# A change to a kernel

A Trainium2 kernel in raw Bass. Each change is traced through the code before it is run; then its result is given, and at the end why.

## The inputs

The reference program's inputs, by name, type and shape:

~~~text
x: float32 [50000, 256]
src: int32 [12500]
dst: int32 [12500]
L0_gnn_W: float32 [256, 8, 32]
L0_gnn_att_src: float32 [8, 32]
L0_gnn_att_dst: float32 [8, 32]
L0_gnn_bias: float32 [256]
L1_gnn_thetas: float32 [3, 256, 256]
L1_gnn_phis: float32 [3, 256, 256]
L1_gnn_gammas: float32 [3, 256]
L1_gnn_betas: float32 [3, 256]
~~~

## The kernel

This version passes the check below. Parts that the changes do not touch are left out, as marked.

~~~python
from contextlib import ExitStack
import struct
import concourse.bass as bass
from concourse import mybir
from concourse.alu_op_type import AluOpType as ALU
ACT = mybir.ActivationFunctionType
AX = mybir.AxisListType
F32 = mybir.dt.float32
I32 = mybir.dt.int32
P = 128
N = 50000
E = 12500
D = 256
H = 8
HD = D // H
L = 3
G = 4
SUP = G * P
NS = -(-E // SUP)
EP = NS * SUP
NC = EP // P
EPS = 1e-5
SLOPE = 0.2
BIG = 1e30
SKIP = 65536
ZERO_SLOT = EP - 1
assert E < EP and EP < P * P and N < SKIP
MID = 25000
UP = 24872
DOWN = 57895
PAD_ID = 57384
PAD_KEY = struct.unpack("<f", struct.pack("<I", ((PAD_ID - UP) << 16) | PAD_ID))[0]
IDP = 125
IDC = E // IDP
assert IDP * IDC == E and MID - UP >= 128 and DOWN - N < SKIP // 2 + DOWN
NB = P // H
BQ = EP // NB
assert NB * BQ == EP
# ... lines 39 to 45 stand in the diff
assert ROOT * ROOT == D
def gnn(nc, x, src, dst, w, att_src, att_dst, bias, theta_t, phi_t, gammas, betas, out):
    ctx = ExitStack()
    with ctx:
        def sem(name):
            return ctx.enter_context(nc.semaphore(name))
        def sb(name, shape, dt=F32):
            return ctx.enter_context(nc.sbuf_tensor(name, shape, dt))
        same_dram = nc.dram_tensor("same", (EP,), F32).ap()
        next_dram = nc.dram_tensor("next_same", (EP,), F32).ap()
        neg_dram = nc.dram_tensor("not_same", (EP,), F32).ap()
        end_dram = nc.dram_tensor("last_of", (EP,), F32).ap()
        slot_dram = nc.dram_tensor("slot_of", (P * (-(-N // P)), 1), I32).ap()
        score_dram = nc.dram_tensor("scores", (H, EP), F32).ap()
        alpha_dram = nc.dram_tensor("alphas", (H, EP), F32).ap()
        xd_dram = nc.dram_tensor("x_dst", (EP, D), F32).ap()
        x1_dram = nc.dram_tensor("x1", (N, D), F32).ap()
# ... lines 63 to 69 stand in the diff
            return arena[0:rows, lo:lo + n]
        ident = sb("ident", [P, P])
        shift_down = sb("shift_down", [P, P])
# ... lines 73 to 79 stand in the diff
        w_sb = sb("w_sb", [P, 2, D])
        v_att = sb("v_att", [P, 2, 2, H])
        gb = sb("gb", [P, 2, L, 2])
        eps_b = sb("eps_b", [P, 1])
        idx = sb("idx", [P, 6, NC], I32)
        slot_of_pos = sb("slot_of_pos", [P, NC], I32)
        slot = sb("slot", [P, NC], I32)
        D_DST, S_SRC, D_SRC, S_DST, D_END, S_END = range(6)
        ps = ctx.enter_context(nc.psum_tensor("ps", [P, 8, 512], F32))
        bank = [ps[:, i, :] for i in range(8)]
        s_const = sem("const")
        s_key_pad = sem("key_pad")
        s_ids = sem("ids")
        s_params = sem("params")
        s_bias = sem("bias")
        s_signs = sem("signs")
        s_sign_col = sem("sign_col")
        s_keys = sem("keys")
        s_sort = sem("sort")
        s_sort_turned = sem("sort_turned")
        s_decoded = sem("decoded")
        s_edge_cols = sem("edge_cols")
        s_masks = sem("masks")
        s_masks_stored = sem("masks_stored")
        s_lists = sem("lists")
        s_lists_turned = sem("lists_turned")
        s_idx = sem("idx")
        s_weights = sem("weights")
        s_theta = sem("theta")
        s_phi = sem("phi")
        s_slot_init = sem("slot_init")
# ... lines 111 to 113 left out
        s_pre_x = [sem(f"pre_x_{b}") for b in range(PRE_RING)]
# ... lines 115 to 121 left out
        s_pre_stored = [sem(f"pre_stored_{b}") for b in range(PRE_RING)]
        s_row_got = [sem("row_got_0"), sem("row_got_1")]
        s_row_turned = sem("row_turned")
        s_row_kept = sem("row_kept")
        s_xd_stored = [sem("xd_stored_0"), sem("xd_stored_1")]
        s_logits = sem("logits")
        s_score = sem("score")
        s_score_stored = [sem("score_stored_0"), sem("score_stored_1")]
        s_h_done = sem("h_done")
# ... lines 131 to 134 left out
        s_soft = sem("soft")
        s_soft_flags = sem("soft_flags")
# ... lines 137 to 143 left out
        s_num = sem("num")
        s_num_turned = sem("num_turned")
# ... lines 146 to 158 left out
        s_conv_kept = sem("conv_kept")
        s_near_kept = sem("near_kept")
        s_far_got = [sem(f"far_got_{b}") for b in range(3)]
        s_far_done = sem("far_done")
        s_near_done = sem("near_done")
        s_conv_scan = sem("conv_scan")
        s_conv_summed = sem("conv_summed")
        s_conv_ends = sem("conv_ends")
        s_conv_squared = sem("conv_squared")
        s_agg_turned = sem("agg_turned")
        s_agg_kept = sem("agg_kept")
        s_agg_stored = [sem("agg_stored_0"), sem("agg_stored_1")]
        s_agg_ready = sem("agg_ready")
        s_bn_steps = sem("bn_steps")
        s_bn_std = sem("bn_std")
        s_bn_var = sem("bn_var")
        s_bn_ready = sem("bn_ready")
        s_c_steps = sem("c_steps")
        s_c_turned = sem("c_turned")
        s_state = sem("state")
        s_state_c = sem("state_c")
        s_fin_rows = sem("fin_rows")
        s_fin_x = [sem("fin_x_0"), sem("fin_x_1")]
        s_fin_sum = sem("fin_sum")
        s_fin_put = [sem("fin_put_0"), sem("fin_put_1")]
        s_fin_done = sem("fin_done")
        s_dense_x = [sem(f"dense_x_{b}") for b in range(DENSE_RING)]
        s_dense_y = sem("dense_y")
        s_dense_squares = sem("dense_squares")
        s_dense_std = sem("dense_std")
        s_dense_newton = sem("dense_newton")
# ... lines 190 to 229 stand in the diff
        carry_col = sb("carry_col", [P, 2])
        MR = 3
# ... lines 232 to 238 stand in the diff
        inv1 = sb("inv1", [P, 2, G])
        step1 = sb("step1", [P, G])
        shift1 = sb("shift1", [P, 2, G])
        RC = 3
        conv_in = part_of(0, 6144).rearrange("p (b a g f) -> p b a g f", b=RC, a=2, g=G)
        far_t = part_of(6144, 2048).rearrange("p (b j q) -> p b j q", b=2, j=2)
        near_t = part_of(8192, 2048).rearrange("p (b j q) -> p b j q", b=2, j=2)
        agg_rows = part_of(10240, 2048).rearrange("p (b g f) -> p b g f", b=2, g=G)
# ... lines 247 to 255 stand in the diff
        bn_scale = sb("bn_scale", [P, 2])
        bn_shift = sb("bn_shift", [P, 2])
        y_tile = part_of(0, DENSE_RING * PR * D).rearrange("p (b r f) -> p b r f", b=DENSE_RING, r=PR)
        fin_x = part_of(10240, 2048).rearrange("p (b g f) -> p b g f", b=2, g=G)
        fin_rows = part_of(12288, 2048).rearrange("p (b g f) -> p b g f", b=2, g=G)
        fin_t = part_of(14336, 2048).rearrange("p (b j q) -> p b j q", b=2, j=2)
        unused = part_of(16384, PR * D).rearrange("p (r f) -> p r f", r=PR)
        c_rows = part_of(18944, D)
        cvec = sb("cvec", [P, 2])
        cmean = sb("cmean", [P, 2])
        cmat = part_of(19200, P)
        msq = sb("msq", [P, DENSE_RING, PR])
        def in_steps(stages, count):
            for s in range(count + max(lag for lag, _ in stages)):
                for lag, f in stages:
                    if 0 <= s - lag < count:
                        f(s - lag)
        def node_rows(g):
            if g == PG:
                return slice(PG * P * PR, N), PTAIL, 1
            return slice(g * P * PR, (g + 1) * P * PR), P, PR
        def setup_pool(pl):
            pl.memset(sort_buf[0], PAD_KEY).then_inc(s_key_pad, 1)
            pl.memset(ident[:, :], 0.0).then_inc(s_const, 1)
            pl.memset(signs[:, :, :], 1.0).then_inc(s_const, 1)
            pl.wait_ge(s_const, 2)
            pl.affine_select(out=ident[:, :], in_=ident[:, :], compare_op=ALU.not_equal, fill=1.0, base=0,
                             pattern=[[-1, P]], channel_multiplier=1).then_inc(s_const, 1)
            def flip(k, period, lo, hi):
                pl.memset(signs[:, k, :].rearrange("p (a b) -> p a b", b=period)[:, :, lo:hi], -1.0).then_inc(s_signs, 1)
            flip(0, 2, 1, 2)
# ... lines 287 to 293 left out
            pl.memset(slot_fill, ZERO_SLOT).then_inc(s_const, 1)
# ... lines 295 to 307 left out
        def setup_sync(sp):
            for k, ids in enumerate((dst, src)):
                sp.dma_start(ids_i[0:IDP, k, :], ids[0:E].rearrange("(p q) -> p q", q=IDC)).then_inc(s_ids, 16)
            sp.dma_start(rbias[:, :], bias.partition_broadcast(P)).then_inc(s_bias, 16)
            sp.dma_start(w_sb[:, :, :], w.rearrange("(k p) n -> p k n", p=P)).then_inc(s_params, 16)
            sp.dma_start(att[:, 0, :], att_src.partition_broadcast(P)).then_inc(s_params, 16)
            sp.dma_start(att[:, 1, :], att_dst.partition_broadcast(P)).then_inc(s_params, 16)
# ... lines 315 to 319 left out
            sp.dma_start(slot_dram.rearrange("(p r) c -> p (r c)", p=P), slot_fill).then_inc(s_slot_init, 16)
        PARAMS = 6 * 16
        def keys_dve(v):
# ... lines 323 to 330 left out
            i, f, m, top, ti = (a[0:IDP, :, :] for a in (ids_i, ids_f, id_sel, id_top, id_top_i))
# ... lines 332 to 338 left out
            keys = sort_buf[0].bitcast(I32).rearrange("p (k q) -> p k q", k=2)
            for k in range(2):
                s(v.tensor_tensor(keys[0:IDP, k, 0:IDC], ti[:, k, :], i[:, 1 - k, :], ALU.bitwise_or))
        turned_keys = [bank[5][:, 0:2 * P], bank[6][:, 0:2 * P]]
        def sort_dve(v):
# ... lines 344 to 349 left out
            def flip_free(k):
                nonlocal n
                a = sort_buf[cur].rearrange("p (l q) -> p l q", l=2)
                v.tensor_tensor(a, a, signs[:, k, :].unsqueeze(1).to_broadcast([P, 2, P]), ALU.mult).then_inc(s_sort, 1)
                n += 1
                done()
            def flip_partition(k):
                nonlocal n
                v.tensor_scalar(sort_buf[cur], sort_buf[cur], sign_col[:, k:k + 1], None, ALU.mult).then_inc(s_sort, 1)
                n += 1
                done()
            def exchange(source, bit):
                nonlocal n, cur
                a = source.rearrange("p (x t b) -> p x t b", t=2, b=1 << bit)
                o = sort_buf[1 - cur].rearrange("p (x t b) -> p x t b", t=2, b=1 << bit)
# ... lines 365 to 369 left out
            def exchange_turned(source, bit):
                nonlocal n, cur
                a = source.rearrange("p (x t b) -> p x t b", t=2, b=1 << bit)
                c = sort_buf[cur].rearrange("p (x t b) -> p x t b", t=2, b=1 << bit)
                o = sort_buf[1 - cur].rearrange("p (x t b) -> p x t b", t=2, b=1 << bit)
# ... lines 375 to 383 left out
            for k in range(1, 7):
                for bit in range(k - 1, -1, -1):
                    exchange(sort_buf[cur], bit)
# ... lines 387 to 392 left out
            for bit in range(6, -1, -1):
                exchange(sort_buf[cur], bit)
            for k in range(8, 15):
# ... lines 396 to 399 left out
                for bit in range(k - 9, -1, -1):
                    exchange(sort_buf[cur], bit)
# ... lines 402 to 404 left out
                for bit in range(5, -1, -1):
                    exchange(sort_buf[cur], bit)
# ... lines 407 to 424 left out
        def sort_pe(pe):
            pe.wait_ge(s_const, 3)
            pe.wait_ge(s_signs, SIGNS)
            for c, k in enumerate((0, 2, 3, 4, 5, 6, 7, 8)):
                pe.transpose(bank[7][:, c:c + 1], signs[0:1, k, :], ident[0:1, 0:1]).then_inc(s_sign_col, 1)
            for i, (n, cur) in enumerate(SORT_MARKS):
                pe.wait_ge(s_sort, n)
                for k in range(2):
                    pe.transpose(turned_keys[i % 2][:, k * P:(k + 1) * P], sort_buf[cur][:, k * P:(k + 1) * P], ident[:, :]).then_inc(s_sort_turned, 1)
        def lists_dve(v):
            keys = sort_buf[SORTED].bitcast(I32)
# ... lines 436 to 441 left out
            s(v.tensor_scalar(low_i, keys, 0xFFFF, None, ALU.bitwise_and))
            s(v.tensor_scalar(top_i, keys, 16, 0xFFFF, ALU.logical_shift_right, ALU.bitwise_and))
            s(v.tensor_copy(low_f.rearrange("p k q -> p (k q)"), low_i))
            s(v.tensor_copy(top_f, top_i))
            s(v.tensor_scalar(top_sel, top_f, float(SKIP // 2), None, ALU.is_ge))
            s(v.tensor_scalar(top_add, top_f, -2.0, float(DOWN - UP), ALU.mult, ALU.add))
            s(v.tensor_tensor(top_add, top_add, top_sel, ALU.mult))
            s(v.scalar_tensor_tensor(ext[:, :, 1:P + 1], top_f.rearrange("p (k q) -> p k q", k=2), float(UP + 1),
                                     top_add.rearrange("p (k q) -> p k q", k=2), ALU.add, ALU.add))
            v.wait_ge(s_edge_cols, 2)
            s(v.tensor_copy(ext[:, :, 0], bank[7][:, 8:10]))
            s(v.tensor_copy(ext[:, :, P + 1], bank[7][:, 10:12]))
            s(v.tensor_tensor(cont, ext[:, :, 1:P + 2], ext[:, :, 0:P + 1], ALU.is_equal))
            v.scalar_tensor_tensor(end_id, cont[:, :, 1:P + 1], float(SKIP), ext[:, :, 1:P + 1], ALU.mult, ALU.add).then_inc(s_lists, 1)
            v.tensor_scalar(s_mask[:, 0, :], cont[:, 1, 0:P], BIG, -BIG, ALU.mult, ALU.add).then_inc(s_masks, 1)
            v.tensor_scalar(s_mask[:, 1, :], cont[:, 1, 1:P + 1], -1.0, 1.0, ALU.mult, ALU.add).then_inc(s_masks, 1)
            v.wait_ge(s_lists_turned, 6)
            quad = bank[0].rearrange("p (i q) -> p i q", q=P)
            v.tensor_scalar(idx[:, D_DST:S_SRC + 1, :], quad[:, 0:2, 0:NC], -1.0, float(N - 1), ALU.add, ALU.min).then_inc(s_idx, 1)
            v.tensor_scalar(idx[:, D_SRC:S_DST + 1, :], quad[:, 2:4, 0:NC], float(N - 1), None, ALU.min).then_inc(s_idx, 1)
            v.tensor_scalar(idx[:, D_END:S_END + 1, :], bank[1].rearrange("p (i q) -> p i q", q=P)[:, 0:2, 0:NC], -1.0, None, ALU.add).then_inc(s_idx, 1)
        def lists_pe(pe):
            pe.wait_ge(s_const, CONST)
            pe.wait_ge(s_decoded, 8)
            pe.matmul(bank[7][:, 8:10], shift_down[:, :], ext[:, :, P], start=True, stop=True).then_inc(s_edge_cols, 1)
            pe.matmul(bank[7][:, 10:12], shift_up[:, :], ext[:, :, 1], start=True, stop=True).then_inc(s_edge_cols, 1)
            for k in range(2):
                pe.transpose(bank[0][:, k * P:(k + 1) * P], ext[:, k, 1:P + 1], ident[:, :]).then_inc(s_lists_turned, 1)
            for k in range(2):
                pe.transpose(bank[0][:, (2 + k) * P:(3 + k) * P], low_f[:, k, :], ident[:, :]).then_inc(s_lists_turned, 1)
            pe.wait_ge(s_lists, 1)
            for k in range(2):
                pe.transpose(bank[1][:, k * P:(k + 1) * P], end_id[:, k, :], ident[:, :]).then_inc(s_lists_turned, 1)
        def lists_sync(sp):
# ... lines 476 to 478 left out
            put(same_dram, cont[0:NC, 0, 0:P])
            put(next_dram, cont[0:NC, 0, 1:P + 1])
            sp.wait_ge(s_masks, 2)
            put(neg_dram, s_mask[0:NC, 0, :])
            put(end_dram, s_mask[0:NC, 1, :])
            sp.wait_ge(s_masks_stored, 64)
        def soft_masks_sync(sp):
# ... lines 486 to 488 left out
            for flat, tile in ((same_dram, sm), (next_dram, nx)):
                for h in range(H):
                    sp.dma_start(tile[h * NB:(h + 1) * NB, :], flat.rearrange("(b q) -> b q", q=BQ)).then_inc(s_soft_in, 16)
        def weights_dve(v):
# ... lines 493 to 499 left out
            for a in range(2):
                for k in range(2):
                    s(v.tensor_tensor(watt, w_sb[:, k, :], att[:, a, :], ALU.mult))
                    s(v.tensor_reduce(v_att[:, a, k, :], watt.rearrange("p (h d) -> p h d", h=H), AX.X, ALU.add))
        def slots_pool(pl):
            pl.wait_ge(s_idx, 3)
            pl.wait_ge(s_slot_init, 16)
            for c in range(NC):
                pl.indirect_dma_start(slot_dram[:, :], bass.IndirectOffsetOnAxis(ap=idx[:, S_END, c:c + 1], axis=0),
                                      slot_of_pos[:, c:c + 1], None, bounds_check=N - 1, oob_is_err=False).then_inc(s_slot_put, 16)
# ... lines 510 to 513 left out
        def pre_load(a, g):
            rows, p, r = node_rows(g)
            b, u = g % PRE_RING, g // PRE_RING
            if u:
                a.wait_ge(s_pre_stored[b], 16 * u)
            a.dma_start(pre[0:p, b, 0:r, :], x[rows, :].rearrange("(p r) f -> p r f", r=r)).then_inc(s_pre_x[b], 16)
        def pre_store(a, g):
            rows, p, r = node_rows(g)
            b = g % PRE_RING
            a.wait_ge(s_pre_normed, g + 1)
            a.dma_start(x1_dram[rows, :].rearrange("(p r) f -> p r f", r=r), pre[0:p, b, 0:r, :]).then_inc(s_pre_stored[b], 16)
# ... lines 525 to 528 left out
        def pre_stats(v, g):
            rows, p, r = node_rows(g)
            b, u, e = g % PRE_RING, g // PRE_RING, g % 2
# ... lines 532 to 550 left out
        def pre_finish(v, g):
            rows, p, r = node_rows(g)
            b, e = g % PRE_RING, g % 2
            i, d, var = inv[0:p, b, 0:r], step[0:p, 0:r], mv[0:p, e, 0:r, 1]
            v.wait_ge(s_pre_std, g + 1)
            if g >= PRE_RING:
                v.wait_ge(s_pre_normed, g - PRE_RING + 1)
# ... lines 558 to 565 left out
            v.scalar_tensor_tensor(shift[0:p, b, 0:r], mv[0:p, e, 0:r, 0], -1.0, i, ALU.mult, ALU.mult).then_inc(s_pre_shift, 1)
            v.wait_ge(s_pre_shift, g + 1)
        def pre_norm(a, g):
            rows, p, r = node_rows(g)
            b = g % PRE_RING
            a.wait_ge(s_pre_shift, g + 1)
            for n in range(r):
                o = pre[0:p, b, n, :]
                m = a.activation(o, o, ACT.Identity, scale=inv[0:p, b, n:n + 1], bias=shift[0:p, b, n:n + 1])
            m.then_inc(s_pre_normed, 1)
        def gat_pool(pl):
            pl.wait_ge(s_idx, 3)
            for t in range(NS):
                par = t % 2
                if t > 1:
                    pl.wait_ge(s_row_turned, 4 * (t - 1))
                    pl.wait_ge(s_xd_stored[par], 16 * (t // 2))
# ... lines 583 to 586 left out
        def gat_pe(pe):
# ... lines 588 to 598 left out
            def products(t):
# ... lines 600 to 606 left out
                m.then_inc(s_logits, 1)
                for j in range(2):
                    if t:
                        pe.wait_ge(s_h_kept, 2 * t - 1 + j)
                    for k in range(2):
                        m = pe.matmul(bank[5 + j], w_sb[:, k, j * P:(j + 1) * P], turned[:, par, 0, k, :], start=(k == 0), stop=(k == 1))
                    m.then_inc(s_h_done, 1)
            in_steps([(0, turn), (1, products)], NS)
        def gat_keep(a, t):
            par = t % 2
            if t > 1:
                a.wait_ge(s_logits, t - 1)
                a.wait_ge(s_h_done, 2 * (t - 1))
            for n in range(4):
                a.wait_ge(s_row_turned, 4 * t + n + 1)
                a.activation(turned[:, par, 1 - n // 2, n % 2, :], bank[n], ACT.Copy).then_inc(s_row_kept, 1)
        def gat_keep_h(a, t):
            for j in range(2):
                a.wait_ge(s_h_done, 2 * t + j + 1)
                a.activation(h_big[:, t, j, :], bank[5 + j], ACT.Identity, bias=bias_t[:, j:j + 1]).then_inc(s_h_kept, 1)
        def gat_score(v, t):
            par = t % 2
            v.wait_ge(s_logits, t + 1)
            if t > 1:
                v.wait_ge(s_score_stored[par], 16 * (t // 2))
            v.tensor_copy(score[:, par, :], bank[4][0:H, :]).then_inc(s_score, 1)
        def xd_store(sp, t):
            sp.wait_ge(s_row_got[t % 2], 128 * (t // 2 + 1))
            sp.dma_start(xd_dram[t * SUP:(t + 1) * SUP, :].rearrange("(g p) f -> p g f", p=P), rows_in[:, t % 2, 1, :, :]).then_inc(s_xd_stored[t % 2], 16)
        def score_store(sp, t):
            sp.wait_ge(s_score, t + 1)
# ... lines 638 to 643 stand in the diff
            v.tensor_reduce(soft_col[:, 3:4], nx, AX.X, ALU.min).then_inc(s_soft_flags, 1)
            v.wait_ge(s_soft_flags, 4)
            v.tensor_scalar(soft_col[:, 0:2], soft_col[:, 2:4], BIG, -BIG, ALU.mult, ALU.add).then_inc(s_soft_flags, 1)
            v.wait_ge(s_soft_flags, 5)
        def soft_flags_pe(pe):
            pe.wait_ge(s_soft_flags, 5)
            for k in range(4):
                pe.transpose(bank[7][0:1, k * P:(k + 1) * P], soft_col[:, k:k + 1], ident[:, :]).then_inc(s_soft_rows, 1)
        def soft_rows_dve(v):
            v.wait_ge(s_soft_rows, 4)
            v.tensor_copy(soft_row[:, :, :], bank[7][0:1, :].rearrange("p (k q) -> p k q", k=4)).then_inc(s_soft_flags, 1)
            v.wait_ge(s_soft_flags, 6)
# ... lines 656 to 661 stand in the diff
            v.tensor_tensor_scan(bw[:, ::-1], gate_n[:, ::-1], value[:, ::-1], first[1], fold, step_no).then_inc(s_soft, 1)
        def soft_carry_pe(pe, at, rows_before, cols_before):
            pe.wait_ge(s_soft, at + 2)
            pe.transpose(bank[7][0:1, 0:P], fw[:, BQ - 1:BQ], ident[:, :]).then_inc(s_soft_rows, 1)
            pe.transpose(bank[7][0:1, P:2 * P], bw[:, 0:1], ident[:, :]).then_inc(s_soft_rows, 1)
            pe.wait_ge(s_soft, at + 4)
            pe.transpose(bank[7][:, 256:257], carry_row[:, 0, 0:P], ident[0:1, 0:1]).then_inc(s_soft_cols, 1)
            pe.transpose(bank[7][:, 257:258], carry_row[:, 1, 1:P + 1], ident[0:1, 0:1]).then_inc(s_soft_cols, 1)
        def soft_carry_dve(v, at, rows_before, cols_before, fold, merge, gate):
            v.wait_ge(s_soft_rows, rows_before + 2)
            v.tensor_tensor_scan(carry_row[:, 0, 1:P + 1], soft_row[:, gate, :], bank[7][0:1, 0:P], 0.0, fold, merge).then_inc(s_soft, 1)
            v.tensor_tensor_scan(carry_row[:, 1, 0:P][:, ::-1], soft_row[:, gate + 1, :][:, ::-1], bank[7][0:1, P:2 * P][:, ::-1],
                                 0.0, fold, merge).then_inc(s_soft, 1)
        def soft_cols_dve(v, at, cols_before):
            v.wait_ge(s_soft_cols, cols_before + 2)
            v.tensor_copy(carry_col[:, :], bank[7][:, 256:258]).then_inc(s_soft, 1)
            v.wait_ge(s_soft, at + 5)
        def soft_max_1(v):
            v.wait_ge(s_scores_in, 16)
            v.scalar_tensor_tensor(sc, sc, SLOPE, sc, ALU.mult, ALU.max).then_inc(s_leaky, 1)
            v.wait_ge(s_leaky, 1)
            soft_scans(v, ALU.max, ALU.add, neg_s, neg_n, sc, (-BIG, -BIG))
        def soft_max_2(v):
            soft_carry_dve(v, 0, 4, 0, ALU.add, ALU.max, 0)
        def soft_max_3(v):
            soft_cols_dve(v, 0, 0)
            soft_scans(v, ALU.max, ALU.add, neg_s, neg_n, sc, (carry_col[:, 0:1], carry_col[:, 1:2]))
            v.wait_ge(s_soft, 7)
            v.tensor_tensor(fw, fw, bw, ALU.max).then_inc(s_soft, 1)
            v.wait_ge(s_soft, 8)
            v.tensor_tensor(sc, sc, fw, ALU.subtract).then_inc(s_soft, 1)
        def soft_exp_act(a):
            a.wait_ge(s_soft, 9)
            a.activation(sc, sc, ACT.Exp).then_inc(s_soft_exp, 1)
        def soft_sum_1(v):
            v.wait_ge(s_soft_exp, 1)
            v.wait_ge(s_soft, 9)
            soft_scans(v, ALU.add, ALU.mult, sm, nx, sc, (0.0, 0.0))
        def soft_sum_2(v):
            soft_carry_dve(v, 9, 6, 2, ALU.mult, ALU.add, 2)
        def soft_sum_3(v):
            soft_cols_dve(v, 9, 2)
            soft_scans(v, ALU.add, ALU.mult, sm, nx, sc, (carry_col[:, 0:1], carry_col[:, 1:2]))
            v.wait_ge(s_soft, 16)
            v.tensor_tensor(fw, fw, sc, ALU.subtract).then_inc(s_soft, 1)
            v.wait_ge(s_soft, 17)
            v.scalar_tensor_tensor(fw, fw, 1e-16, bw, ALU.add, ALU.add).then_inc(s_soft, 1)
            v.wait_ge(s_soft, 18)
            v.reciprocal(bw, fw).then_inc(s_soft, 1)
            v.wait_ge(s_soft, 19)
            v.tensor_tensor(sc, sc, bw, ALU.mult).then_inc(s_alpha, 1)
        def alpha_sync(sp):
            sp.wait_ge(s_alpha, 1)
            sp.dma_start(alpha_dram.rearrange("h (b q) -> (h b) q", q=BQ), sc).then_inc(s_alpha_stored, 16)
            sp.wait_ge(s_alpha_stored, 16)
            for par in range(2):
                sp.wait_ge(s_xd_stored[par], 16 * (NS // 2 + 1 - par))
        def msg_load(sp, t):
            b = t % MR
            if t == 0:
                sp.wait_ge(s_logits, NS)
                sp.wait_ge(s_h_done, 2 * NS)
            if t >= MR:
                sp.wait_ge(s_num, 2 * (t - MR) + 2)
            for j in range(2):
                sp.dma_start(al[:, b, j, :], alpha_dram[4 * j:4 * j + 4, t * SUP:(t + 1) * SUP].unsqueeze(1).to_broadcast([4, HD, SUP])).then_inc(s_msg_in[b], 16)
            sp.dma_start(same_b[:, b, :], same_dram[t * SUP:(t + 1) * SUP].partition_broadcast(P)).then_inc(s_msg_in[b], 16)
            if t >= MR:
                sp.wait_ge(s_x1_sum, t - MR + 1)
            sp.dma_start(xd[:, b, :, :], xd_dram[t * SUP:(t + 1) * SUP, :].rearrange("(g p) f -> p g f", p=P)).then_inc(s_msg_in[b], 16)
        MSG_IN = 4 * 16
        def msg_dve(v):
            v.wait_ge(s_h_kept, 2 * NS)
            def sums(t):
                par, b = t % 2, t % MR
                v.wait_ge(s_msg_in[b], MSG_IN * (t // MR + 1))
                v.tensor_tensor(al[:, b, :, :], al[:, b, :, :], h_big[:, t, :, :], ALU.mult).then_inc(s_msg, 1)
                v.wait_ge(s_msg, t + 1)
                if t > 1:
# ... lines 741 to 746 stand in the diff
            def rows(t):
                par = t % 2
                v.wait_ge(s_num_turned, t + 1)
                v.scalar_tensor_tensor(x1_big[:, t, :, :], ps[:, 2 * par:2 * par + 2, :].rearrange("p b (s f) -> p (b s) f", f=D), 0.0,
                                       xd[:, t % MR, :, :], ALU.max, ALU.add).then_inc(s_x1_sum, 1)
                v.wait_ge(s_x1_sum, t + 1)
                for n in range(G):
                    m = v.bn_stats(stat1[:, par, n, :], x1_big[:, t, n, :])
                m.then_inc(s_x1_stat, 1)
                v.wait_ge(s_x1_stat, t + 1)
                if t > 1:
                    v.wait_ge(s_x1_std, t - 1)
                for n in range(G):
                    m = v.bn_aggr(mv1[:, par, n, :], stat1[:, par, n, :])
                m.then_inc(s_x1_mv, 1)
            def finish(t):
                par = t % 2
                i, d, var = inv1[:, par, :], step1[:, :], mv1[:, par, :, 1]
                v.wait_ge(s_x1_std, t + 1)
                if t > 1:
                    v.wait_ge(s_x1_normed, t - 1)
                v.reciprocal(i, std1[:, par, :]).then_inc(s_x1_newton, 1)
                v.wait_ge(s_x1_newton, 4 * t + 1)
                v.scalar_tensor_tensor(d, i, -0.5, i, ALU.mult, ALU.mult).then_inc(s_x1_newton, 1)
                v.wait_ge(s_x1_newton, 4 * t + 2)
                v.scalar_tensor_tensor(d, var, EPS, d, ALU.add, ALU.mult).then_inc(s_x1_newton, 1)
                v.wait_ge(s_x1_newton, 4 * t + 3)
                v.scalar_tensor_tensor(i, d, 1.5, i, ALU.add, ALU.mult).then_inc(s_x1_newton, 1)
                v.wait_ge(s_x1_newton, 4 * t + 4)
                v.scalar_tensor_tensor(shift1[:, par, :], mv1[:, par, :, 0], -1.0, i, ALU.mult, ALU.mult).then_inc(s_x1_shift, 1)
                v.wait_ge(s_x1_shift, t + 1)
            in_steps([(2, finish), (0, sums), (1, rows)], NS)
        def msg_pe(pe):
            pe.wait_ge(s_h_kept, 2 * NS)
            def turn(t):
# ... lines 782 to 785 left out
                for g in range(G):
                    for j in range(2):
                        m = pe.transpose(bank[2 * par + g // 2][:, (g % 2) * D + j * P:(g % 2) * D + (j + 1) * P],
                                         num[:, par, j, g * P:(g + 1) * P], ident[:, :])
                m.then_inc(s_num_turned, 1)
# ... lines 791 to 803 left out
                    m = a.activation(o, o, ACT.Identity, scale=inv1[:, par, n:n + 1], bias=shift1[:, par, n:n + 1])
                m.then_inc(s_x1_normed, 1)
            in_steps([(0, stds), (1, normed)], NS)
        def x1_pool(pl):
            for b in range(PRE_RING):
                pl.wait_ge(s_pre_stored[b], 16 * len(range(b, PG + 1, PRE_RING)))
            for t in range(NS):
                pl.wait_ge(s_x1_normed, t + 1)
                for g in range(G):
                    pl.indirect_dma_start(x1_dram[:, :], bass.IndirectOffsetOnAxis(ap=idx[:, D_END, t * G + g:t * G + g + 1], axis=0),
                                          x1_big[:, t, g, :], None, bounds_check=N - 1, oob_is_err=False).then_inc(s_x1_put, 16)
            pl.wait_ge(s_x1_put, 16 * NC)
        def theta_sync(sp):
            for l in range(L):
                sp.dma_start(thp[:, l, 0, :, :], theta_t[l].rearrange("(k p) n -> p k n", p=P)).then_inc(s_theta, 16)
                sp.dma_start(thp[:, l, 1, :, :], phi_t[l].rearrange("(k p) n -> p k n", p=P)).then_inc(s_theta, 16)
        def theta_dve(v):
            v.wait_ge(s_theta, 2 * L * 16)
            for l in range(L):
                v.tensor_tensor(thp[:, l, 1, :, :], thp[:, l, 1, :, :], thp[:, l, 0, :, :], ALU.subtract).then_inc(s_phi, 1)
        turn_bank = [bank[0], bank[1]]
        far_bank = [bank[2], bank[3]]
        near_bank = [bank[4], bank[5]]
        row_bank = [bank[6], bank[7]]
        def half(j, t):
            return h_big[:, t, j, :]
        def turns_before(l, t):
            return 4 * t if l == 0 else 4 * NS + 2 * NS * (l - 1) + 2 * t
        def tiles_before(par, l, t):
            return l * (NS // 2 + 1 - par) + t // 2
        def ring_before(b, l, t):
            return l * len(range(b, NS, RC)) + t // RC
# ... lines 836 to 842 stand in the diff
                sp.dma_start(mask_n[:, t % 2, :], end_dram[t * SUP:(t + 1) * SUP].partition_broadcast(P)).then_inc(s_conv_mask[t % 2], 16)
            def keep_near(t):
                b = t % RC
                sp.wait_ge(s_conv_got[b], 128 * (t // RC + 1))
                sp.dma_start(x1s_dram[t * SUP:(t + 1) * SUP, :].rearrange("(g p) f -> p g f", p=P), conv_in[:, b, 0, :, :]).then_inc(s_x1s_stored[b], 16)
            def store(t):
                sp.wait_ge(s_agg_kept, 2 * (l * NS + t) + 2)
                sp.dma_start(agg_dram[l][t * SUP:(t + 1) * SUP, :].rearrange("(g p) f -> p g f", p=P), agg_rows[:, t % 2, :, :]).then_inc(s_agg_stored[t % 2], 16)
            in_steps([(0, masks)] + ([(1, keep_near)] if l == 0 else []) + ([(3, store)] if l < L - 1 else []), NS)
            if l < L - 1:
                for par in range(2):
                    sp.wait_ge(s_agg_stored[par], 16 * tiles_before(par, l + 1, 0))
                sp.sem_inc(s_agg_ready, 1)
            if l == 0:
                for b in range(RC):
                    sp.wait_ge(s_x1s_stored[b], 16 * len(range(b, NS, RC)))
                sp.sem_inc(s_x1s_ready, 1)
        def first_pool(pl):
            for t in range(NS):
                b = t % RC
                if t >= RC:
                    pl.wait_ge(s_x1s_stored[b], 16 * (t // RC))
                    pl.wait_ge(s_conv_turned, turns_before(0, t - RC + 1))
                for a, k in ((1, S_DST), (0, S_SRC)):
                    for g in range(G):
                        pl.indirect_dma_start(conv_in[:, b, a, g, :], None, x1_dram[:, :],
                                              bass.IndirectOffsetOnAxis(ap=idx[:, k, t * G + g:t * G + g + 1], axis=0)).then_inc(s_conv_got[b], 16)
        def later_pool(pl, l):
            pl.wait_ge(s_agg_ready, l)
            if l == 1:
                pl.wait_ge(s_x1s_ready, 1)
# ... lines 874 to 880 left out
        def conv_pe(pe, l):
            if l == 0:
                pe.wait_ge(s_phi, L)
# ... lines 884 to 898 left out
            def products(t):
                tl, par = l * NS + t, t % 2
                for j in range(2):
# ... lines 902 to 904 left out
                    for k in range(2):
                        m = pe.matmul(far_bank[j], thp[:, l, 0, k, j * P:(j + 1) * P], far_t[:, par, k, :], start=(k == 0), stop=(k == 1))
                    m.then_inc(s_far_done, 1)
                for j in range(2):
# ... lines 909 to 914 left out
                    for k in range(2):
                        m = pe.matmul(near_bank[j], thp[:, l, 1, k, j * P:(j + 1) * P], near_t[:, par, k, :], start=(k == 0), stop=(k == 1))
# ... lines 917 to 927 left out
            in_steps([(0, turn), (1, products)] + ([(2, rows)] if l < L - 1 else []), NS)
        def conv_act(a, l):
# ... lines 930 to 961 left out
            in_steps([(0, keep), (2, squares)] + ([(3, keep_rows)] if l < L - 1 else []), NS)
        def conv_dve(v, l):
            for t in range(NS):
                tl, par = l * NS + t, t % 2
                v.wait_ge(s_conv_mask[par], 32 * (tiles_before(par, l, t) + 1))
                for j in range(2):
                    v.wait_ge(s_far_done, 2 * tl + j + 1)
                    initial = runmax[:, 1 - par, j, SUP - 1:SUP] if t else 0.0
                    v.tensor_tensor_scan(runmax[:, par, j, :], mask[:, par, :], far_bank[j], initial, ALU.add, ALU.max).then_inc(s_conv_scan, 1)
# ... lines 971 to 974 left out
                for j in range(2):
                    v.wait_ge(s_conv_summed, 2 * tl + j + 1)
                    v.scalar_tensor_tensor(half(j, t), summed[:, j, :], 0.0, mask_n[:, par, :], ALU.max, ALU.mult,
# ... lines 978 to 980 left out
        def norm_dve(v, l):
# ... lines 982 to 989 left out
            s(v.tensor_scalar(bn[:, 0:2, :], tot[:, :, :], 1.0 / N, None, ALU.mult))
# ... lines 991 to 1026 left out
        def final_sync(sp):
            sp.wait_ge(s_conv_squared, 2 * NS * L)
# ... lines 1029 to 1033 left out
        def final_act(a):
            a.wait_ge(s_bn_ready, L)
# ... lines 1036 to 1066 left out
        def final_pool(pl):
            for t in range(NS):
                par = t % 2
                pl.wait_ge(s_fin_sum, t + 1)
                for g in range(G):
                    pl.indirect_dma_start(x1_dram[:, :], bass.IndirectOffsetOnAxis(ap=idx[:, S_END, t * G + g:t * G + g + 1], axis=0),
                                          fin_rows[:, par, g, :], None, bounds_check=N - 1, oob_is_err=False).then_inc(s_fin_put[par], 16)
# ... lines 1074 to 1076 left out
        def dense_sync(sp):
# ... lines 1078 to 1089 left out
            in_steps([(DENSE_RING - 1, store), (0, load)], PG + 1)
            for b in range(DENSE_RING):
                sp.wait_ge(s_dense_stored[b], 16 * len(range(b, PG + 1, DENSE_RING)))
        def dense_dve(v):
# ... lines 1094 to 1099 left out
            def normed(g):
                rows, p, r = node_rows(g)
                b = g % DENSE_RING
                i, d, var = inv[0:p, g % 2, 0:r], step[0:p, 0:r], msq[0:p, b, 0:r]
# ... lines 1104 to 1112 left out
                for n in range(r):
                    o = y_tile[0:p, b, n, :]
                    m = v.tensor_scalar(o, o, inv[0:p, g % 2, n:n + 1], None, ALU.mult)
                m.then_inc(s_dense_normed, 1)
            in_steps([(0, add), (1, normed)], PG + 1)
        def dense_act(a):
            for g in range(PG + 1):
# ... lines 1120 to 1133 left out
        EARLY = NS
        @block.sync
        def _(sp):
# ... lines 1137 to 1148 left out
            for l in range(L):
# ... lines 1150 to 1153 left out
        def _(pool):
# ... lines 1155 to 1159 left out
            for l in range(1, L):
# ... lines 1161 to 1163 left out
        def _(act):
            for g in range(PRE_RING):
# ... lines 1166 to 1168 left out
            def pre_turnover(g):
                pre_norm(act, g)
                pre_store(act, g)
                if 1 <= g and g - 1 + PRE_RING <= PG:
                    pre_load(act, g - 1 + PRE_RING)
            for s in range(NS + 2):
                if s < NS:
                    gat_keep(act, s)
                if 1 <= s <= NS:
                    gat_keep_h(act, s - 1)
                    pre_std(act, s - 1)
                if 2 <= s:
                    pre_turnover(s - 2)
            for g in range(EARLY, PG + 1):
                if g == EARLY + 2:
                    soft_exp_act(act)
                pre_std(act, g)
                pre_turnover(g)
            msg_act(act)
            for l in range(L):
                conv_act(act, l)
                norm_act(act, l)
            final_act(act)
            dense_act(act)
        @block.vector
        def _(dve):
            rbias_dve(dve)
            keys_dve(dve)
            sort_dve(dve)
            lists_dve(dve)
            weights_dve(dve)
            for t in range(NS):
                gat_score(dve, t)
# ... lines 1202 to 1211 stand in the diff
                pre_stats(dve, g)
                g += 1
            soft_max_1(dve)
            one_group()
            soft_max_2(dve)
            one_group()
            soft_max_3(dve)
            one_group()
            soft_sum_1(dve)
            one_group()
            soft_sum_2(dve)
            one_group()
            soft_sum_3(dve)
            while g <= PG:
                one_group()
            pre_finish(dve, PG)
            theta_dve(dve)
            msg_dve(dve)
            for l in range(L):
                conv_dve(dve, l)
                norm_dve(dve, l)
            last_state_dve(dve)
            final_dve(dve)
            dense_dve(dve)
        @block.tensor
        def _(pe):
            sort_pe(pe)
            lists_pe(pe)
            gat_pe(pe)
            soft_flags_pe(pe)
            soft_carry_pe(pe, 0, 4, 0)
            soft_carry_pe(pe, 9, 6, 2)
            msg_pe(pe)
            for l in range(L):
# ... lines 1246 to 1248 left out
def layout(x, src, dst, L0_gnn_W, L0_gnn_att_src, L0_gnn_att_dst, L0_gnn_bias,
           L1_gnn_thetas, L1_gnn_phis, L1_gnn_gammas, L1_gnn_betas):
    import numpy as np
    by_feature = lambda a: np.ascontiguousarray(np.asarray(a).reshape(L, 2, P).transpose(2, 0, 1))
# ... lines 1253 to 1260 left out
def kernel(x, src, dst, L0_gnn_W, L0_gnn_att_src, L0_gnn_att_dst, L0_gnn_bias,
# ... lines 1262 to 1269 left out
    out = nc.dram_tensor("out", (N, D), F32, kind="ExternalOutput").ap()
# ... lines 1271 to 1273 left out
~~~

## The check

Each version is built for the chip and then run in the instruction-level simulator with its race detector on. The run must end, and the outputs must be finite and agree with the reference within bounds. A version can fail by a data race, a semaphore race, a deadlock, NaN or inf, wrong values, a read of memory that it has not written, or a refusal by the build. The simulator fills memory that was never written with NaN and refuses most reads of bytes that still belong to an earlier tile.

## Change 1, to the kernel above

~~~diff
--- before.py
+++ after.py
@@ -39,7 +39,7 @@
 PR = 10
 PG = N // (P * PR)
 PTAIL = N - PG * P * PR
-PRE_RING = 3
+PRE_RING = 4
 assert 0 < PTAIL <= P
 DENSE_RING = 4
 ROOT = 16
@@ -63,7 +63,7 @@
         x1s_dram = nc.dram_tensor("x1_src", (EP, D), F32).ap()
         agg_dram = [nc.dram_tensor(f"agg{l}", (EP, D), F32).ap() for l in range(L - 1)]
         big = sb("big", [P, NS * 2 * SUP])
-        ARENA = 21472
+        ARENA = 21504
         arena = sb("arena", [P, ARENA])
         def part_of(lo, n, rows=P):
             assert lo + n <= ARENA
@@ -73,7 +73,6 @@
         shift_up = sb("shift_up", [P, P])
         center = sb("center", [P, 2, D])
         ones = sb("ones", [P, P])
-        signs = part_of(0, 9 * P).rearrange("p (k q) -> p k q", k=9)
         sign_col = sb("sign_col", [P, 8])
         rbias = sb("rbias", [P, D])
         bias_t = sb("bias_t", [P, 2])
@@ -190,40 +189,41 @@
         s_dense_normed = sem("dense_normed")
         s_dense_stored = [sem(f"dense_stored_{b}") for b in range(DENSE_RING)]
         block = ctx.enter_context(nc.Block())
-        SORT = 15872
-        ids_i = part_of(SORT, 2 * IDC).bitcast(I32).rearrange("p (k q) -> p k q", k=2)
-        ids_f = part_of(SORT + 200, 2 * IDC).rearrange("p (k q) -> p k q", k=2)
-        id_sel = part_of(SORT + 400, 2 * IDC).rearrange("p (k q) -> p k q", k=2)
-        id_top = part_of(SORT + 600, 2 * IDC).rearrange("p (k q) -> p k q", k=2)
-        id_top_i = part_of(SORT + 800, 2 * IDC).bitcast(I32).rearrange("p (k q) -> p k q", k=2)
-        sort_buf = [part_of(SORT + 1000 + 256 * i, 256) for i in range(2)]
-        low_i = part_of(SORT + 1512, 256).bitcast(I32)
-        top_i = part_of(SORT + 1768, 256).bitcast(I32)
-        top_f = part_of(SORT + 2024, 256)
-        top_sel = part_of(SORT + 2280, 256)
-        top_add = part_of(SORT + 2536, 256)
-        ext = part_of(SORT + 2792, 260).rearrange("p (k q) -> p k q", k=2)
-        cont = part_of(SORT + 3052, 258).rearrange("p (k q) -> p k q", k=2)
-        low_f = part_of(SORT + 3310, 256).rearrange("p (k q) -> p k q", k=2)
-        end_id = part_of(SORT + 3566, 256).rearrange("p (k q) -> p k q", k=2)
-        s_mask = part_of(SORT + 3822, 256).rearrange("p (k q) -> p k q", k=2)
-        slot_fill = part_of(SORT + 4078, -(-N // P)).bitcast(I32)
-        att = part_of(SORT + 4480, 512).rearrange("p (a f) -> p a f", a=2)
-        watt = part_of(SORT + 4992, 256)
+        ids_i = part_of(0, 2 * IDC).bitcast(I32).rearrange("p (k q) -> p k q", k=2)
+        ids_f = part_of(200, 2 * IDC).rearrange("p (k q) -> p k q", k=2)
+        id_sel = part_of(400, 2 * IDC).rearrange("p (k q) -> p k q", k=2)
+        id_top = part_of(600, 2 * IDC).rearrange("p (k q) -> p k q", k=2)
+        id_top_i = part_of(800, 2 * IDC).bitcast(I32).rearrange("p (k q) -> p k q", k=2)
+        sort_buf = [part_of(1000 + 256 * i, 256) for i in range(2)]
+        low_i = part_of(1512, 256).bitcast(I32)
+        top_i = part_of(1768, 256).bitcast(I32)
+        top_f = part_of(2024, 256)
+        top_sel = part_of(2280, 256)
+        top_add = part_of(2536, 256)
+        ext = part_of(2792, 260).rearrange("p (k q) -> p k q", k=2)
+        low_f = part_of(3052, 256).rearrange("p (k q) -> p k q", k=2)
+        signs = part_of(3308, 9 * P).rearrange("p (k q) -> p k q", k=9)
+        LISTS = 18432
+        cont = part_of(LISTS, 258).rearrange("p (k q) -> p k q", k=2)
+        end_id = part_of(LISTS + 258, 256).rearrange("p (k q) -> p k q", k=2)
+        s_mask = part_of(LISTS + 514, 256).rearrange("p (k q) -> p k q", k=2)
+        slot_fill = part_of(LISTS + 770, -(-N // P)).bitcast(I32)
+        att = part_of(LISTS + 1161, 512).rearrange("p (a f) -> p a f", a=2)
+        watt = part_of(LISTS + 1673, 256)
         rows_in = part_of(0, 4096).rearrange("p (b a g f) -> p b a g f", b=2, a=2, g=G)
         turned = part_of(4096, 4096).rearrange("p (b a j q) -> p b a j q", b=2, a=2, j=2)
         pre = part_of(8192, PRE_RING * PR * D).rearrange("p (b r f) -> p b r f", b=PRE_RING, r=PR)
         stat = sb("stat", [P, 2, PR, 6])
         mv = sb("mv", [P, 2, PR, 2])
         std = sb("std", [P, 2, PR])
-        inv = sb("inv", [P, 3, PR])
+        inv = sb("inv", [P, PRE_RING, PR])
         step = sb("step", [P, PR])
-        shift = sb("shift", [P, 3, PR])
+        shift = sb("shift", [P, PRE_RING, PR])
         score = sb("score", [H, 2, SUP])
         h_big = big[:, :].rearrange("p (t j q) -> p t j q", t=NS, j=2)
         x1_big = big[:, :].rearrange("p (t g f) -> p t g f", t=NS, g=G)
-        soft = [part_of(SORT + i * BQ, BQ) for i in range(7)]
-        sc, sm, nx, neg_s, neg_n, fw, bw = soft
+        sm, nx = [part_of(LISTS + i * BQ, BQ) for i in range(2)]
+        sc, neg_s, neg_n, fw, bw = [part_of(i * BQ, BQ) for i in range(5)]
         soft_col = sb("soft_col", [P, 4])
         soft_row = sb("soft_row", [1, 4, P])
         carry_row = sb("carry_row", [1, 2, P + 1])
@@ -232,7 +232,7 @@
         al = part_of(0, MR * 1024).rearrange("p (b j q) -> p b j q", b=MR, j=2)
         xd = part_of(3072, MR * 1024).rearrange("p (b g f) -> p b g f", b=MR, g=G)
         same_b = part_of(6144, MR * 512).rearrange("p (b q) -> p b q", b=MR)
-        num = part_of(18944, 2048).rearrange("p (b j q) -> p b j q", b=2, j=2)
+        num = part_of(8192, 2048).rearrange("p (b j q) -> p b j q", b=2, j=2)
         stat1 = sb("stat1", [P, 2, G, 6])
         mv1 = sb("mv1", [P, 2, G, 2])
         std1 = sb("std1", [P, 2, G])
@@ -247,9 +247,9 @@
         runmax = part_of(12288, 2048).rearrange("p (b j q) -> p b j q", b=2, j=2)
         summed = part_of(14336, 1024).rearrange("p (j q) -> p j q", j=2)
         sq = part_of(15360, 512)
-        thp = part_of(15872, 3072).rearrange("p (l a k f) -> p l a k f", l=L, a=2, k=2)
-        mask = part_of(18944, 1024).rearrange("p (b q) -> p b q", b=2)
-        mask_n = part_of(19968, 1024).rearrange("p (b q) -> p b q", b=2)
+        thp = part_of(18432, 3072).rearrange("p (l a k f) -> p l a k f", l=L, a=2, k=2)
+        mask = part_of(15872, 1024).rearrange("p (b q) -> p b q", b=2)
+        mask_n = part_of(16896, 1024).rearrange("p (b q) -> p b q", b=2)
         part = sb("part", [P, 2, 2, NS])
         tot = sb("tot", [P, 2, 2])
         bn = sb("bn", [P, 5, 2])
@@ -638,6 +638,8 @@
             sp.dma_start(score_dram[:, t * SUP:(t + 1) * SUP], score[:, t % 2, :]).then_inc(s_score_stored[t % 2], 16)
         def soft_flags_dve(v):
             v.wait_ge(s_soft_in, 2 * H * 16)
+            v.wait_ge(s_logits, NS)
+            v.wait_ge(s_h_done, 2 * NS)
             v.tensor_scalar(neg_s, sm, BIG, -BIG, ALU.mult, ALU.add).then_inc(s_soft_flags, 1)
             v.tensor_scalar(neg_n, nx, BIG, -BIG, ALU.mult, ALU.add).then_inc(s_soft_flags, 1)
             v.tensor_reduce(soft_col[:, 2:3], sm, AX.X, ALU.min).then_inc(s_soft_flags, 1)
@@ -656,6 +658,7 @@
         def soft_in_sync(sp):
             for par in range(2):
                 sp.wait_ge(s_score_stored[par], 16 * (NS // 2 + 1 - par))
+            sp.wait_ge(s_h_done, 2 * NS)
             sp.dma_start(sc, score_dram.rearrange("h (b q) -> (h b) q", q=BQ)).then_inc(s_scores_in, 16)
         def soft_scans(v, step_no, fold, gate_s, gate_n, value, first):
             v.tensor_tensor_scan(fw, gate_s, value, first[0], fold, step_no).then_inc(s_soft, 1)
@@ -741,6 +744,8 @@
                     v.wait_ge(s_num_turned, t - 1)
                 if t:
                     v.wait_ge(s_num, 2 * t)
+                else:
+                    v.wait_ge(s_pre_stored[0], 16 * len(range(0, PG + 1, PRE_RING)))
                 for j in range(2):
                     v.tensor_tensor_scan(num[:, par, j, :], same_b[:, b, :], al[:, b, j, :],
                                          num[:, 1 - par, j, SUP - 1:SUP] if t else 0.0, ALU.mult, ALU.add).then_inc(s_num, 1)
@@ -836,7 +841,8 @@
         def conv_sync(sp, l):
             def masks(t):
                 if l == 0 and t == 0:
-                    sp.wait_ge(s_num_turned, NS)
+                    for k in range(PRE_RING):
+                        sp.wait_ge(s_pre_stored[k], 16 * len(range(k, PG + 1, PRE_RING)))
                 if l or t > 1:
                     sp.wait_ge(s_conv_ends, 2 * (l * NS + max(t - 1, 0)))
                 sp.dma_start(mask[:, t % 2, :], neg_dram[t * SUP:(t + 1) * SUP].partition_broadcast(P)).then_inc(s_conv_mask[t % 2], 16)
@@ -1202,10 +1208,9 @@
                 if t:
                     pre_finish(dve, t - 1)
                 pre_stats(dve, t)
-                if t == 5:
-                    soft_flags_dve(dve)
+            g = EARLY
+            soft_flags_dve(dve)
             soft_rows_dve(dve)
-            g = EARLY
             def one_group():
                 nonlocal g
                 pre_finish(dve, g - 1)
~~~

### Trace

1. The diff in order.
- `PRE_RING` 3 to 4: `pre`, `s_pre_x`, `s_pre_stored`.
- `ARENA` 21472 to 21504.
- `signs` leaves offset 0.
- Sort temporaries move to 0..3308 and `signs` to 3308..4460. `cont`, `end_id`, `s_mask`, `slot_fill`, `att`, `watt` move to 18432..20361.
- `inv` and `shift` get `PRE_RING` rows.
- `sm`, `nx` go to 18432..20032, and `sc`, `neg_s`, `neg_n`, `fw`, `bw` to 0..4000.
- `num` moves to 8192, `thp` to 18432, `mask`/`mask_n` to 15872.
- `soft_flags_dve` gains two waits and is called after the `NS` loop.
- `soft_in_sync` gains a wait on `s_h_done`.
- `sums(0)` waits on `s_pre_stored[0]`. The first `masks` waits on all `s_pre_stored` instead of `s_num_turned`.

2. Space. NS=25, EP=12800, NC=100, BQ=800, PG=39. `pre` ends at 8192+4*2560=18432, where `LISTS` starts. `thp` ends at 18432+3072=21504=`ARENA`, so the assert in `part_of` holds. Bytes per partition: `big` 102400, `arena` 86016, and the other printed tensors about 19884 (among them `score` 4096, `idx` 2400, `center`, `w_sb` and `soft_row` 2048 each, `carry_row` 1032). The sum is about 208300. The Trainium skill's SBUF page gives about 208 KiB (212992) usable; growth is 128+40+40=208 bytes. It fits. Two semaphores are added, and the printed names are fewer than the 256 on the core, of which some are reserved.

3. Ring of 4. Initial loads cover groups 0..3. `pre_turnover(g)` loads g+3 for g=1..36, so 4..39, all 40 groups. Load 4 has b=0, u=1 and waits for 16, the store of group 0 issued one turnover earlier. Load 39 has b=3, u=9 and waits for 144: groups 3..35 give nine stores. `inv[.., b, ..]` has four rows, and `pre_finish` waits on `g - PRE_RING + 1`. This closes.

4. Do gathers into `rows_in` (0..4096) hit live sort data? `gat_pool` begins `pl.wait_ge(s_idx, 3)`. The index writes follow `v.wait_ge(s_lists_turned, 6)`, which follows the PE reads of `ext`, `low_f` and `end_id`; `s_edge_cols` covers the two matmuls. `low_f` and `signs` therefore die before the first gather. `turned` (4096..) is written after `s_row_turned`, later still. Closed by those waits.

5. `sm`/`nx` loads now overwrite `cont`, `end_id`, `s_mask`, `slot_fill` and part of `att` (19593..20105). The waits at the head of `soft_masks_sync` are left out, so whether the `att` and `slot_fill` reads are covered is not decidable here. `s_masks_stored` 64 covers the mask stores in `lists_sync`.

6. Does the moved `soft_flags_dve` deadlock? `s_logits` 25 and `s_h_done` 50 need PE `products(24)`, which needs `s_h_kept` 48, from `gat_keep_h(23)` at ACT step s=24. At that step ACT needs `pre_stats(23)` and `pre_finish(22)`, both issued inside the DVE loop before the new waits. No cycle.

7. Who still uses 0..4000 when the soft buffers are first written? `neg_s` is 800..1600, `neg_n` 1600..2400. The layout `b a g f` puts `rows_in[:, 0, 1]` at 1024..2048 and `rows_in[:, 1, 1]` at 3072..4096. Two kinds of reader exist. PE transposes of `rows_in` precede `products`, so `s_logits` 25 covers them. The other is `xd_store`: `sp.dma_start(xd_dram[...], rows_in[:, t % 2, 1, :, :]).then_inc(s_xd_stored[t % 2], 16)`.

8. Last trip: t=24, par 0, source 1024..2048, started after `s_row_got[0]` reaches 128*13. Its completion takes `s_xd_stored[0]` to 16*13=208. Who waits for 208? `gat_pool` at t=24 waits `16 * (t // 2)`=192, the store of t=22. The printed wait for 208 is in `alpha_sync`, `16 * (NS // 2 + 1 - par)`, after `s_alpha`, long after the softmax.

9. Do the waits of `soft_flags_dve` order it after that store? `s_logits` and `s_h_done` come from PE, which consumes `rows_in` and `turned` without waiting on `s_xd_stored` in the printed lines. `s_soft_in` counts mask loads. Could those be issued behind `xd_store(24)`? In the passing version the DVE waited for `s_soft_in` at t=5, before `gat_score(6)`, and `gat_keep`'s ring through `s_logits` and score handling cannot get far ahead; the call order on sync is unchanged, so the mask loads cannot depend on the last tile. Even if issued later, the Trainium skill's DMA page says completion is not FIFO per issuing engine. Thus `v.tensor_scalar(neg_s, sm, ...)` writes 1024..1600 with nothing ordering it after the DMA read of 1024..2048. `neg_n` also writes 1600..2048.

10. Second place: `fw` (2400..3200) and `bw` (3200..4000) overlap the source of `xd_store(23)`, 3072..4096. `soft_max_1` waits `s_scores_in`, whose load waits on `s_score_stored` and `s_h_done`, again not on `s_xd_stored[1]`. `sc` at 0..800 lies in the a=0 part and touches PE reads only, which the added `s_h_done` wait closes.

11. `num` at 8192..10240 lies inside ring slot 0 (8192..10752). `sums(0)` waits `16*10`=160, all ten stores of groups 0,4,..36. It closes. Later `near_t` shares those bytes; its inputs pass through `x1_pool`, after `s_x1_normed`, after `s_num_turned`, so it is ordered.

12. `mask`, `mask_n` (15872..17920) lie in slot 3 and the first load waits for every `s_pre_stored`. The dropped `s_num_turned` wait guarded `num`, which no longer shares the bytes. `thp` overlaps `sm`, `nx`; its old place held `sc`, the source of the alpha store, so a load there had to follow that store, and `sm`, `nx` are dead by then. `c_rows` and `cmat` (18944..19328) fall in the layer-0 part of `thp` (18432..19456); their users are left out. `al` and `xd` over the soft buffers come after `s_alpha_stored` through the alpha dependence.

13. Weighing: the ring, sizes and message buffers hold up. The new soft buffers take `rows_in` bytes with waits for the PE reader and none for the DMA reader. That missing order exists on every schedule, first at `neg_s` against `xd_store(24)`, then at `fw`/`bw` against `xd_store(23)`. The forecast is a data race in SBUF; if the store lost the timing, `x_dst` would also be corrupted.

Verdict before the run: it fails with a data race (chance of passing: 6 in 100).

### Result

The version failed with a data race.

~~~text
RaceCondition: Single-core race (core 0)
WRITE(arena) without proper synchronization with prior op READ(arena) that updates xd_stored_0 to 208, but this WRITE only waited on xd_stored_0 >= 192. The prior op is SDMA packets on HWDGE queue of SP (qSPDynamicHW) engines 0,1,2,3,4,5,6,7,8,9,10,11,12,13,14,15 (#77 on engine 0).
Prior Instruction I-184 :  SP DMACopy wait:S[row_got_0]>=1664 out=[dt.float32@x_dst_set+3145728:[[256, 128], [32768, 4], [1, 256]]] in=[dt.float32@arena_set+1024:[[21504, 128], [256, 4], [1, 256]]] queue=qSPDynamicHW mode=Copy oob_is_err=True cce_op=AluOpType.bypass single_packet=False ant_dge_precooked=True  update:S[xd_stored_0]+=16
Current Instruction I-8935 : DVE TensorScalarPtr wait:S[h_done]>=50 out=[dt.float32@arena_set+800:[[21504, 128], [1, 800]]] in=[dt.float32@arena_set+18432:[[21504, 128], [1, 800]], 1000000000000000000000000000000, -1000000000000000000000000000000] op0=AluOpType.mult reverse0=False op1=AluOpType.add reverse1=False apply_transpose=False is_tensor_scalar_addr=False is_scalar_tensor_tensor=False is_tensor_tensor_scan=False negate_second_output=False  update:S[soft_flags]++1
~~~

## Trying a fix

Steps 8 to 10 found it: I-8935 is the `neg_s` write at 800..1600, I-184 is `xd_store(24)`, which ends at 208 while the DVE is covered only to 192. `soft_flags_dve` must wait for both final `s_xd_stored` counts, which also covers `neg_n`, `fw` and `bw`.

~~~diff
--- before.py
+++ after.py
@@ -641,4 +641,6 @@
             v.wait_ge(s_logits, NS)
             v.wait_ge(s_h_done, 2 * NS)
+            for par in range(2):
+                v.wait_ge(s_xd_stored[par], 16 * (NS // 2 + 1 - par))
             v.tensor_scalar(neg_s, sm, BIG, -BIG, ALU.mult, ALU.add).then_inc(s_soft_flags, 1)
             v.tensor_scalar(neg_n, nx, BIG, -BIG, ALU.mult, ALU.add).then_inc(s_soft_flags, 1)
~~~

The waits are for 208 and 192, the totals of thirteen even and twelve odd stores, as in `alpha_sync`. Every DVE write into 800..4000 then follows both DMA readers. No space or semaphore is added. The stores need only gathered rows and, at most, scores issued before `soft_flags_dve`, so a deadlock is unlikely. The remaining risk is a later fault around `num`, `thp`, `c_rows` or `cmat`, whose neighbours are partly left out. Chance of passing: 83 in 100.

The patched version passed the check.

The run confirms that waiting for both final `s_xd_stored` counts clears the reported race and adds no deadlock; the patched version was not run on a chip. The patch cures the fault. It gives up overlap of the soft flag work with the last stores. The try says that `soft_flags_dve` must wait for both counts, but the report calls only for the even one: `xd_store(23)` shares bytes with `fw` and `bw` alone, and these are written after `s_scores_in`. If `xd_store(23)` is issued ahead of the `sc` load on the sync queue, whose order is not printed, the odd wait only adds order. Neither wait was tested alone. The same waits in `alpha_sync` are now implied through `s_alpha` and could go.

## Why change 1 failed

The deciding rule is in the Trainium skill's DMA page and agrees with the message: a DMA's own semaphore shows that it is done only at the full count. In the passing kernel the soft buffers started at 15872, clear of `rows_in`, so the wait in `alpha_sync` was early enough. A chip is exposed too, since late packets would store `neg_s` values in `x_dst`; not run.

The trace in hindsight. Steps 7 and 8 decided it and hold, and so does the finding of step 9 on `neg_s` and `neg_n`. The argument in step 9 that begins "Even if issued later" fails. A mask load has 16 rows on each side and spreads over the same 16 engines as `xd_store(24)`; issued behind that store on the same queue, its full count would show that the store's reads are over. The finding needs the mask loads to be ahead of the store.

Step 10's second pair, `fw`/`bw` against `xd_store(23)`, does not follow from the printed lines, so step 13 was wrong to say that it is unordered on every schedule, and the try was wrong to count step 10 among those that found the fault. Within one ring a later packet's write comes after an earlier packet's read. The store and the `sc` load both span 128 partitions and use all 16 engines of the SP queue, so if the store is issued first, `s_scores_in` at 16 shows that its reads are over. The sync order is not printed, and no run names this pair.

Step 5 (`att`, `slot_fill` under `sm`, `nx`) and step 12 (`c_rows`, `cmat`, the `thp` load) rested on left-out lines; the patched version keeps those placements and the check accepts them. Step 9's view of the mask loads rested partly on the unprinted sync order.

To carry over. When a buffer is moved onto bytes that a DMA store reads, list every reader of the old bytes and order the new write after each. For a store on the sync queue and a new write by a compute instruction, as here, that takes the store's full completion count, or the full count of a later DMA that writes behind it in every ring the store uses; a semaphore from another engine that reads the same rows and has not waited for the store does not order the DMA.
